# A change to a kernel

A Trainium2 kernel in raw Bass. Each change is traced through the code before it is run; then its result is given, and at the end why.

## The inputs

From the reference program:

~~~python
kernel_name = 'mk_lm_tower_d2_tok_ids512_r4_e5d470'
~~~

The reference program's inputs, by name, type and shape:

~~~text
x: int32 [128, 128]
L0_tok_conv_w: float32 [128, 8000, 3]
L0_attn_Wq: float32 [128, 128]
L0_attn_Wk: float32 [128, 128]
L0_attn_Wv: float32 [128, 128]
L0_attn_gn_weight: float32 [128]
L0_attn_gn_bias: float32 [128]
L0_ffn_gate_w: float32 [128, 8]
L0_ffn_gate_b: float32 [8]
L0_ffn_w1: float32 [8, 128, 512]
L0_ffn_b1: float32 [8, 512]
L0_ffn_w2: float32 [8, 512, 128]
L0_ffn_b2: float32 [8, 128]
L1_attn_wq: complex64 [8, 16, 16]
L1_attn_wk: complex64 [8, 16, 16]
L1_attn_wv: complex64 [8, 16, 16]
L1_attn_w1: complex64 [128, 128]
L1_attn_w2: complex64 [128, 128]
L1_attn_gn_scale: float32 [128]
L1_attn_gn_bias: float32 [128]
L1_ffn_gfc1_w: float32 [128, 128]
L1_ffn_gfc1_b: float32 [128]
L1_ffn_gfc2_w: float32 [8, 128]
L1_ffn_gfc2_b: float32 [8]
L1_ffn_W1: float32 [512, 128]
L1_ffn_b1: float32 [512]
L1_ffn_W2: float32 [128, 512]
L1_ffn_b2: float32 [128]
L1_ffn_ln_g: float32 [128]
L1_ffn_ln_b: float32 [128]
L1_ffn_tv_W1: float32 [8, 512, 128]
L1_ffn_tv_b1: float32 [8, 512]
L1_ffn_tv_W2: float32 [8, 128, 512]
L1_ffn_tv_b2: float32 [8, 128]
L1_ffn_tv_ln_g: float32 [8, 128]
L1_ffn_tv_ln_b: float32 [8, 128]
~~~

## The kernel

This version passes the check below. Parts that the changes do not touch are left out, as marked.

~~~python
from contextlib import ExitStack
import numpy as np
import concourse.bass as bass
from concourse import mybir
ALU = mybir.AluOpType
ACT = mybir.ActivationFunctionType
AX = mybir.AxisListType
F32 = mybir.dt.float32
I32 = mybir.dt.int32
U32 = mybir.dt.uint32
P = 128
T = 128
D = 128
NB = 128
GB = 4
GT = GB * T
NG = NB // GB
TAPS = 3
HEADS = 8
DH = D // HEADS
L = T // 2
# ... lines 22 to 26 left out
TILE = 512
LIST = NB * T + TILE
SLOTS = (2 * NB * T) // TILE + E - 1
SEQS = 16
PASSES = NB // SEQS
SPLIT = P // (E + 1)
ROWS = SPLIT * (E + 1)
# ... lines 34 to 36 left out
class Group:
    def __init__(self, n, par, turn):
        self.n, self.par, self.turn = n, par, turn
    def is_past(self, m):
        return not isinstance(self.n, int) or self.n >= m
    def after(self):
        return Group(self.n + 1, 1 - self.par, self.turn + self.par)
    def before(self):
        return Group(self.n - 1, 1 - self.par, self.turn - (1 - self.par))
HEAD = 4
def run_groups(eng, step, tail=2):
# ... lines 48 to 52 left out
    for n in range(NG - tail, NG):
        step(Group(n, n % 2, n // 2), {NG - 1: "last", NG - 2: "last but one"}.get(n, "near the end"))
def over(ap, shape):
    return ap.to_broadcast(shape)
def retention_phase(nc, h_all, w_all, pos_all, counts, sent_d, ids_d, table_d, wq_d, wqs_d, wkkv_d,
                    gn_w_d, gn_b_d, tabs_d, tabs_c_d, gate_w_d, gate_c_d):
    with ExitStack() as ctx:
        def sb(name, shape, dt=F32):
# ... lines 61 to 68 stand in the diff
        wq = sb("wq", [P, D])
        wqs = sb("wqs", [P, D])
        wkkv = sb("wkkv", [P, 3 * D])
        gn_w = sb("gn_w", [P, 1])
# ... lines 73 to 81 stand in the diff
        eps = sb("eps", [P, 1])
        lg = sb("lg", [P, GB, E])
# ... lines 84 to 97 left out
        rstd = sb("rstd", [P, GB])
        shift = sb("shift", [P, GB])
# ... lines 100 to 106 stand in the diff
        rstd_mid = sb("rstd_mid", [P, GB])
        xn_mid = sb("xn_mid", [P, 2, GB, D])
        xT_mid = sb("xT_mid", [P, GT])
# ... lines 110 to 112 left out
        xT = sb("xT", [P, 2, GT])
# ... lines 114 to 117 left out
        kvs = sb("kvs", [P, GB * HEADS])
        kstd = sb("kstd", [P, GB * HEADS])
        krs = sb("krs", [P, GB * HEADS])
        kn = sb("kn", [P, GB, D])
# ... lines 122 to 132 stand in the diff
        ids_ready = sem("ids_ready")
        tok_made = sem("tok_made")
        h_ready = sem("h_ready")
# ... lines 136 to 141 left out
        xT_ready = sem("xT_ready")
        k_full = sem("k_full")
        krot_ready = sem("krot_ready")
        v_ready = sem("v_ready")
# ... lines 146 to 153 left out
        k_turned = sem("k_turned")
        kT_ready = sem("kT_ready")
# ... lines 156 to 168 stand in the diff
        mid_std = sem("mid_std")
        mid_rstd = sem("mid_rstd")
# ... lines 171 to 174 left out
        mid_xT = sem("mid_xT")
        gated = sem("gated")
        lg_ready = sem("lg_ready")
# ... lines 178 to 183 left out
        placed = sem("placed")
        kept = sem("kept")
        pos_kept = sem("pos_kept")
        weights_step = sem("weights_step")
# ... lines 188 to 195 stand in the diff
            sp.dma_start(ids[:], ids_d).then_inc(ids_loaded, 16)
            sp.dma_start(tabs_c[:], tabs_c_d).then_inc(loaded, 16)
            sp.dma_start(tabs[:], tabs_d).then_inc(loaded, 16)
            sp.dma_start(wkkv[:], wkkv_d).then_inc(loaded, 16)
            sp.dma_start(wq[:], wq_d).then_inc(loaded, 16)
            sp.dma_start(wqs[:], wqs_d).then_inc(loaded, 16)
# ... lines 202 to 206 left out
        def _(pool):
            def take_ids(g):
                if g.is_past(2):
                    pool.wait_ge(h_ready, g.n - 1)
# ... lines 211 to 219 left out
            def scatter(g):
                pool.wait_ge(placed, g.n + 1)
# ... lines 222 to 265 left out
            for n in range(NG - 3, NG):
                scatter(Group(n, n % 2, n // 2))
            for i in range(2):
                pool.wait_ge(scattered[i], (NG // 2) * (2 * GB) * 16)
        @block.tensor
        def _(pe):
# ... lines 272 to 362 stand in the diff
                                 start=False, stop=True).then_inc(ranked, 1)
            def step(g, place):
                nxt = None if place == "last" else g.after()
                ahead = None if place in ("last", "last but one") else nxt.after()
                prev = None if place == "first" else g.before()
# ... lines 368 to 428 stand in the diff
            tok(g1)
            turn_x(g1)
            run_groups(pe, step)
        @block.scalar
        def _(act):
# ... lines 434 to 447 stand in the diff
            def normalise(g):
                act.wait_ge(shift_ready, g.n + 1)
                if g.is_past(1):
                    act.wait_ge(x_turned, g.n)
                for b in range(GB):
                    s = nc.scalar.activation(xn[:, b, :], h_all[:, bass.ds(g.n * GB + b, 1), :], ACT.Identity,
                                             scale=rstd[:, b:b + 1], bias=shift[:, b:b + 1])
                s.then_inc(xn_ready, 1)
            def mid_normalise(g):
# ... lines 457 to 459 left out
                for b in range(GB):
                    s = nc.scalar.activation(xn_mid[:, g.par, b, :], h_all[:, bass.ds(g.n * GB + b, 1), :],
                                             ACT.Identity, scale=rstd_mid[:, b:b + 1], bias=shift_mid[:, b:b + 1])
                s.then_inc(mid_xn, 1)
            def mid_ln_std(g):
                act.wait_ge(mid_mv, g.n + 1)
# ... lines 466 to 472 stand in the diff
                nc.scalar.activation(lg_all[:, at, :], lg[:], ACT.Copy)
                nc.scalar.activation(top_all[:, at, :], top[:, :, 0:2], ACT.Copy).then_inc(kept, 1)
            def k_square(g):
                act.wait_ge(kcen_ready, g.n + 1)
                nc.scalar.activation(ksq[:], kcen[:], ACT.Square).then_inc(ksq_ready, 1)
            def k_std(g):
# ... lines 479 to 490 stand in the diff
                ahead = None if place in ("last", "last but one") else nxt.after()
                prev = None if place == "first" else g.before()
# ... lines 493 to 521 stand in the diff
                    gate_keep(routed)
                    for left in (prev, g):
# ... lines 524 to 535 stand in the diff
            k_std(g0)
            k_copy(g0)
            ln_std(g1)
# ... lines 539 to 544 left out
            for k, sign in ((0, -1.0), (1, 1.0)):
                nc.scalar.activation(w_all[:, :, k], share[:], ACT.Sigmoid, scale=sign).then_inc(weights_step, 1)
        @block.vector
        def _(dve):
            v = nc.vector
            def heads(x):
# ... lines 551 to 567 stand in the diff
                    s = v.bn_stats(stats[:, b, :], h_all[:, bass.ds(g.n * GB + b, 1), :])
                s.then_inc(stats_ready, 1)
# ... lines 570 to 573 left out
            def ln_scale(g):
                dve.wait_ge(std_ready, g.n + 1)
                v.reciprocal(rstd[:], std[:]).then_inc(rstd_ready, 1)
                dve.wait_ge(rstd_ready, g.n + 1)
                v.scalar_tensor_tensor(out=shift[:], in0=mv[:, :, 0], scalar=-1.0, in1=rstd[:], op0=ALU.mult,
                                       op1=ALU.mult).then_inc(shift_ready, 1)
            def k_rotate(g, b):
# ... lines 581 to 594 stand in the diff
                v.tensor_reduce(ksum[:], heads(kx[:]), AX.X, ALU.add).then_inc(ksum_ready, 1)
                dve.wait_ge(ksum_ready, g.n + 1)
                v.scalar_tensor_tensor(
                    out=heads(kcen[:]), in0=over(ksum[:].unsqueeze(2), [P, GB * HEADS, DH]), scalar=-1.0 / DH,
                    in1=heads(kx[:]), op0=ALU.mult, op1=ALU.add).then_inc(kcen_ready, 1)
            def k_var(g):
                dve.wait_ge(ksq_ready, g.n + 1)
                v.tensor_reduce(kvs[:], heads(ksq[:]), AX.X, ALU.add).then_inc(kvs_ready, 1)
            def k_scale(g):
                dve.wait_ge(kstd_ready, g.n + 1)
                v.reciprocal(krs[:], kstd[:]).then_inc(krs_ready, 1)
                dve.wait_ge(krs_ready, g.n + 1)
                if g.is_past(1):
# ... lines 608 to 625 stand in the diff
            def mid_ln_stats(g):
                for b in range(GB):
                    s = v.bn_stats(stats_mid[:, b, :], h_all[:, bass.ds(g.n * GB + b, 1), :])
# ... lines 629 to 633 left out
            def mid_ln_scale(g):
# ... lines 635 to 639 left out
                v.scalar_tensor_tensor(out=shift_mid[:], in0=mv_mid[:, :, 0], scalar=-1.0, in1=rstd_mid[:],
                                       op0=ALU.mult, op1=ALU.mult).then_inc(mid_shift, 1)
            def gate_sum(g):
# ... lines 643 to 645 left out
                v.tensor_tensor(lg[:], route_bank[:, 0:GB * E].rearrange("p (b e) -> p b e", b=GB), gate_b,
                                ALU.add).then_inc(lg_ready, 1)
# ... lines 648 to 655 left out
            def choose(g):
# ... lines 657 to 664 left out
                v.tensor_tensor(both[:], one_hot[:, :, 0, :], one_hot[:, :, 1, :], ALU.add).then_inc(chosen_step, 1)
            def count(g):
                v.tensor_copy(taken[:, 0, :], taken[:, GB, :]).then_inc(chosen_step, 1)
                dve.wait_ge(chosen_step, g.n * 4 + 4)
                for b in range(GB):
                    v.tensor_tensor(taken[:, b + 1, :], taken[:, b, :], both[:, b, :], ALU.add).then_inc(counted, 1)
                    dve.wait_ge(counted, g.n * GB + (b + 1))
            def place_tokens(g):
                dve.wait_ge(ranked, g.n + 1)
                v.tensor_tensor(spot[:], route_bank[:, 0:GB * E].rearrange("p (b e) -> p b e", b=GB), region,
                                ALU.add).then_inc(place_step, 1)
# ... lines 676 to 680 left out
                v.tensor_reduce(pos_f[:], picked[:], AX.X, ALU.add).then_inc(place_step, 1)
# ... lines 682 to 685 left out
                v.tensor_copy(pos_cur[:, g.par, :, :], pos_f[:]).then_inc(placed, 1)
            def step(g, place):
                nxt = None if place == "last" else g.after()
                ahead = None if place in ("last", "last but one") else nxt.after()
# ... lines 690 to 756 stand in the diff
                    gate_sum(routed)
                if place == "last":
                    def rank(g):
                        dve.wait_ge(lg_ready, g.n + 1)
                        find_top(g)
                        dve.wait_ge(top_ready, g.n + 1)
# ... lines 763 to 775 stand in the diff
                    mid_mean_var(g)
# ... lines 777 to 779 left out
                    dve.wait_ge(ranked, NG + 1)
# ... lines 781 to 789 stand in the diff
            ln_stats(g0)
            dve.wait_ge(stats_ready, 1)
            mean_var(g0)
            ln_scale(g0)
            q_rotate(g0, 0)
# ... lines 795 to 801 stand in the diff
            h_sum(g1)
            dve.wait_ge(h_ready, 2)
# ... lines 804 to 806 left out
            ln_scale(g1)
            run_groups(dve, step)
            dve.wait_ge(kept, NG)
            largest = top_all[:, :, 0:1]
            v.tensor_tensor(lg_all[:], lg_all[:], over(largest, [P, NB, E]), ALU.subtract).then_inc(weights_step, 1)
            v.tensor_tensor(top_all[:, :, 1], top_all[:, :, 1], top_all[:, :, 0], ALU.subtract).then_inc(weights_step, 1)
            dve.wait_ge(weights_step, 4)
            v.tensor_reduce(exp_sum[:], lg_all[:], AX.X, ALU.add).then_inc(weights_step, 1)
# ... lines 815 to 817 left out
            v.scalar_tensor_tensor(out=share[:], in0=top_all[:, :, 1], scalar=-1.0, in1=exp_sum[:],
                                   op0=ALU.add, op1=ALU.mult).then_inc(weights_step, 1)
def experts_phase(nc, pos_all, counts, sent_d, done_d, pack_d, slot_d, ident_d):
    with ExitStack() as ctx:
        def sb(name, shape, dt=F32):
            return ctx.enter_context(nc.sbuf_tensor("b_" + name, shape, dt))
        def sem(name):
            return ctx.enter_context(nc.semaphore("b_" + name))
        J = TILE // P
        C = FF // P
        x_bank, y_bank, back_bank = (ctx.enter_context(nc.psum_tensor(f"b_bank{i}", [P, 512], F32)) for i in range(3))
        h_bank = [ctx.enter_context(nc.psum_tensor(f"b_hbank{i}", [P, 512], F32)) for i in range(C)]
        ident = sb("ident", [P, P])
# ... lines 831 to 836 left out
        before = sb("before", [P, SLOTS, E])
# ... lines 838 to 850 left out
        xT = sb("xT", [P, TILE])
# ... lines 852 to 863 left out
        xT_ready = sem("xT_ready")
# ... lines 865 to 938 left out
        def _(pe):
            def turn_x(s):
                pe.wait_ge(x_loaded[s.par], s.turn * 16 + 16)
                if s.is_past(1):
                    pe.wait_ge(xT_ready, s.n)
                for j in range(J):
                    m = nc.tensor.transpose(x_bank[:, j * P:(j + 1) * P], x[:, s.par, j, :], ident[:])
                m.then_inc(x_turned, 1)
# ... lines 947 to 1067 left out
def complex_retention_phase(nc, h_all, w_all, pos_all, done_d, wqk_d, wv_d, w1_d, w2_d, gn_d, decay_d, k_decay_d,
                            q_decay_d, blocks_d, ident_d, tv, tv_d, tv_loaded):
    with ExitStack() as ctx:
        def sb(name, shape, dt=F32):
            return ctx.enter_context(nc.sbuf_tensor("c_" + name, shape, dt))
        def sem(name):
            return ctx.enter_context(nc.semaphore("c_" + name))
        ps = [ctx.enter_context(nc.psum_tensor(f"c_bank{i}", [P, 512], F32)) for i in range(8)]
        score_bank, z_bank, post_bank, work = ps[0:4], ps[4], ps[5], ps[6:8]
# ... lines 1077 to 1084 left out
        decay = sb("decay", [P, 4, L])
# ... lines 1086 to 1088 left out
        ident = sb("ident", [P, P])
        eps = sb("eps", [P, 1])
        pair_mask, of_head = blocks[:, 0:32], (blocks[:, 32:33], blocks[:, 33:34])
        cur_pos = sb("cur_pos", [P, 2, GB, 2], U32)
        rows = sb("rows", [P, 2, GB, 2, D])
# ... lines 1094 to 1099 left out
        xn = sb("xn", [P, 2, GB, D])
        xT = sb("xT", [P, 2, GT])
# ... lines 1102 to 1107 left out
        masked = sb("masked", [P, 2, 4, 2, 2, 2, L])
# ... lines 1109 to 1121 left out
        h_ready = sem("h_ready")
# ... lines 1123 to 1129 left out
        q_ready = sem("q_ready")
# ... lines 1131 to 1134 left out
        v_ready = sem("v_ready")
        state_full = sem("state_full")
        state_ready = sem("state_ready")
        scored = sem("scored")
        mask_done = sem("mask_done")
# ... lines 1140 to 1214 left out
            def turn_x(g):
                pe.wait_ge(xn_ready, g.n + 1)
                if g.is_past(1):
                    pe.wait_ge(state_ready, g.n)
                for b in range(GB):
                    m = nc.tensor.transpose(work[0][:, b * T:(b + 1) * T], xn[:, g.par, b, :], ident[:])
                m.then_inc(x_turned, 1)
            def q_proj(g, i):
                if i == 0:
                    pe.wait_ge(x_copied, g.n * 3 + 1)
                    if g.is_past(1):
                        pe.wait_ge(v_ready, g.n * 2)
                else:
                    pe.wait_ge(x_copied, g.n * 3 + 3)
                nc.tensor.matmul(work[1 - i][:], bilinear[:, i, :], xT[:, g.par, :], start=True,
                                 stop=True).then_inc(q_full, 1)
            def gate(g, place):
                if place == "last":
                    pe.wait_ge(v_ready, g.n * 2 + 2)
                else:
                    pe.wait_ge(q_ready, g.n * 2 + 3)
                nc.tensor.matmul(work[1][:], w1[:], xT[:, g.par, :], start=True, stop=True).then_inc(gate_full, 1)
# ... lines 1237 to 1372 left out
            def ln_std(g):
                act.wait_ge(mv_ready, g.n + 1)
                nc.scalar.activation(std[:], mv[:, :, 1], ACT.Sqrt, bias=eps[:, 0:1]).then_inc(std_ready, 1)
# ... lines 1376 to 1404 left out
            def v_copy(g, i):
                act.wait_ge(v_full, g.n * 2 + i + 1)
                nc.scalar.activation(vx[:, g.par, 2 * i:2 * i + 2, :, :].rearrange("p b c d -> p (b c d)"),
                                     work[i][:], ACT.Copy).then_inc(v_ready, 1)
            def z_copy(g, p):
                act.wait_ge(z_full, g.n * 2 + p + 1)
                nc.scalar.activation(z[:, :, 2 * p:2 * p + 2, :], z_bank[:].rearrange("p (k i t) -> p k i t", k=2, i=2),
                                     ACT.Copy).then_inc(z_ready, 1)
# ... lines 1413 to 1489 left out
            def ln_scale(g):
                dve.wait_ge(std_ready, g.n + 1)
                if g.is_past(1):
                    dve.wait_ge(xn_ready, g.n)
                v.reciprocal(rstd[:], std[:]).then_inc(scale_step, 1)
                dve.wait_ge(scale_step, g.n * 2 + 1)
                v.scalar_tensor_tensor(out=shift[:], in0=mv[:, :, 0], scalar=-1.0, in1=rstd[:], op0=ALU.mult,
                                       op1=ALU.mult).then_inc(scale_step, 1)
            def mask(g, p, r):
                dve.wait_ge(scored, g.n * 8 + 4 * p + (r + 1))
                if r == 0 and g.is_past(1):
                    dve.wait_ge(z_full, g.n * 2 + p - 1)
                v.tensor_tensor(masked[:, p, r, :, :, :, :].rearrange("p i c k t -> p (i c k) t"),
                                score_bank[r][:].rearrange("p (x t) -> p x t", t=L),
                                over(decay[:, r:r + 1, :], [P, 8, L]), ALU.mult).then_inc(mask_done, 1)
# ... lines 1505 to 1611 left out
        rows = slice(DH * h, DH * h + DH)
# ... lines 1613 to 1619 left out
        def sb(name, shape, dt=F32):
            return ctx.enter_context(nc.sbuf_tensor("d_" + name, shape, dt))
        def sem(name):
            return ctx.enter_context(nc.semaphore("d_" + name))
        ps = [ctx.enter_context(nc.psum_tensor(f"d_bank{i}", [P, 512], F32)) for i in range(8)]
        h_bank, out_bank, turn_bank, gate_bank = (ps[0:2], ps[2:4]), ps[4:6], ps[6], ps[7]
# ... lines 1626 to 1628 left out
        ones = sb("ones", [E + 1, P])
# ... lines 1630 to 1634 left out
        diag = sb("diag", [ROWS, SPLIT])
        ident = sb("ident", [P, P])
# ... lines 1637 to 1641 left out
        xn = sb("xn", [P, GB, D])
        xT = sb("xT", [P, 2, SEQS, T])
# ... lines 1644 to 1657 left out
        consts = sem("consts")
# ... lines 1659 to 1667 left out
        xT_ready = sem("xT_ready")
# ... lines 1669 to 1678 left out
        out_full = sem("out_full")
# ... lines 1680 to 1765 left out
            def turn_x(q, i):
                pe.wait_ge(xn_ready, q.n * PG + (i + 1))
                if i or q.is_past(1):
                    pe.wait_ge(xT_ready, q.n * PG + i)
                for b in range(GB):
                    m = nc.tensor.transpose(turn_bank[:, b * T:(b + 1) * T], xn[:, b, :], ident[:])
                m.then_inc(x_turned, 1)
# ... lines 1773 to 2058 left out
def position_tables():
# ... lines 2060 to 2062 left out
    scale = scale_vec[None, :] ** (np.arange(T, dtype=f) / f(512.0))[:, None]
    inv_freq = (f(1.0) / f(10000.0) ** (np.arange(half, dtype=f) / f(half))).astype(f)
    angle = (np.arange(T, dtype=f)[:, None] * inv_freq[None, :]).astype(f)
    sin = np.repeat(np.sin(angle) * scale, 2, axis=-1) * np.where(np.arange(D) % 2 == 0, -1, 1)
    cos = np.repeat(np.cos(angle) * scale, 2, axis=-1)
    gap = np.arange(T)[None, :] - np.arange(T)[:, None]
    decay = np.where(gap >= 0, 0.9 ** np.maximum(gap, 0), 0.0)
    return np.stack([cos, sin, cos.T, sin.T, decay], axis=1).astype(f)
def shifts_and_masks():
# ... lines 2072 to 2077 stand in the diff
    return np.broadcast_to(rows[None, :, None, :], (P, 3, GB, E)).astype(np.float32)
def build(nc, a, out):
    sent = nc.dram_tensor("sent", (LIST * E + TILE * E, D), F32, kind="Internal").ap()
    done = nc.dram_tensor("done", (SLOTS * TILE, D), F32, kind="Internal").ap()
    ident = a["tabs_c"][:, 2 * P:3 * P]
    with ExitStack() as ctx:
        tv_loaded = ctx.enter_context(nc.semaphore("tv_loaded"))
        tv = ctx.enter_context(nc.sbuf_tensor("tv", [ROWS, 2, BLOCKS, P], F32))
        h_all = ctx.enter_context(nc.sbuf_tensor("h_all", [P, NB, D], F32))
# ... lines 2087 to 2141 left out
~~~

## The check

Each version is built for the chip and then run in the instruction-level simulator with its race detector on. The run must end, and the outputs must be finite and agree with the reference within bounds. A version can fail by a data race, a semaphore race, a deadlock, NaN or inf, wrong values, a read of memory that it has not written, or a refusal by the build. The simulator fills memory that was never written with NaN and refuses most reads of bytes that still belong to an earlier tile.

## Change 1, to the kernel above

~~~diff
--- before.py
+++ after.py
@@ -61,8 +61,8 @@
             return ctx.enter_context(nc.sbuf_tensor("a_" + name, shape, dt))
         def sem(name):
             return ctx.enter_context(nc.semaphore("a_" + name))
-        ps = [ctx.enter_context(nc.psum_tensor(f"a_bank{i}", [P, 512], F32)) for i in range(8)]
-        score_bank, out_bank, route_bank, x_bank, k_bank = ps[0:3], ps[3], ps[4], ps[5], ps[6:8]
+        score_banks = [ctx.enter_context(nc.psum_tensor(f"a_scores{i}", [P, 2, 512], F32)) for i in range(2)]
+        z_bank, route_bank, *work = (ctx.enter_context(nc.psum_tensor(f"a_bank{i}", [P, 512], F32)) for i in range(4))
         ids = sb("ids", [P, NB], U32)
         cur_ids = sb("cur_ids", [P, 2 * GB], U32)
         rows = sb("rows", [P, 2, GB, TAPS * D])
@@ -73,9 +73,9 @@
         gn_b = sb("gn_b", [P, 1])
         tabs = sb("tabs", [P, 5, D])
         cos_t, sin_t, cos_c, sin_c, decay = (tabs[:, i, :] for i in range(5))
-        tabs_c = sb("tabs_c", [P, 5 * P + 2])
-        shift_dn, shift_up, ident, earlier, ones = (tabs_c[:, i * P:(i + 1) * P] for i in range(5))
-        even_mask, odd_mask = tabs_c[:, 5 * P:5 * P + 1], tabs_c[:, 5 * P + 1:5 * P + 2]
+        tabs_c = sb("tabs_c", [P, 7 * P + 2])
+        shift_dn, shift_up, ident, earlier, ones, *only = (tabs_c[:, i * P:(i + 1) * P] for i in range(7))
+        of_head = (tabs_c[:, 7 * P:7 * P + 1], tabs_c[:, 7 * P + 1:7 * P + 2])
         gate_w = sb("gate_w", [P, E])
         gate_c = sb("gate_c", [P, 3, GB, E])
         gate_b, expert, region = (gate_c[:, i, :, :] for i in range(3))
@@ -100,7 +100,6 @@
         shift_mid = sb("shift_mid", [P, GB])
         k_parts = sb("k_parts", [P, GB, 2 * D])
         xn = sb("xn", [P, GB, D])
-        outT = sb("outT", [P, GT])
         stats_mid = sb("stats_mid", [P, GB, 6])
         mv_mid = sb("mv_mid", [P, GB, 2])
         std_mid = sb("std_mid", [P, GB])
@@ -122,11 +121,11 @@
         qa = sb("qa", [P, GT])
         qb = sb("qb", [P, GT])
         qx = sb("qx", [P, GT])
-        qsig = sb("qsig", [P, GT])
         qeo = sb("qeo", [P, 2, GB, 2, T])
         kT = sb("kT", [P, 2, GB, T])
-        vpad = sb("vpad", [P, 2, GB, HEADS // 2, 4, DH])
-        masked = sb("masked", [P, 4, 2, 2, T])
+        values_in = sb("values", [P, 2, GB, D])
+        masked = sb("masked", [P, 2, 4, 2, 2, T])
+        z = sb("z", [P, GB, 2, T])
         ids_loaded = sem("ids_loaded")
         loaded = sem("loaded")
         consts = sem("consts")
@@ -156,13 +155,13 @@
         q_full = sem("q_full")
         qrot_ready = sem("qrot_ready")
         qx_ready = sem("qx_ready")
-        qsig_ready = sem("qsig_ready")
         q_ready = sem("q_ready")
         scored = sem("scored")
         mask_done = sem("mask_done")
         pv_done = sem("pv_done")
-        outT_ready = sem("outT_ready")
-        out_turned = sem("out_turned")
+        z_copied = sem("z_copied")
+        out_kept = sem("out_kept")
+        out_full = sem("out_full")
         fin_done = sem("fin_done")
         mid_stats = sem("mid_stats")
         mid_mv = sem("mid_mv")
@@ -188,8 +187,6 @@
         gathered = [sem("gathered0"), sem("gathered1")]
         scattered = [sem("scattered0"), sem("scattered1")]
         LOADS = 9
-        def bank_user(u):
-            return u - 3 if u >= 2 else u - 2
         block = ctx.enter_context(nc.Block())
         @block.sync
         def _(sp):
@@ -272,91 +269,107 @@
             def tok(g):
                 pe.wait_ge(gathered[g.par], g.turn * (16 * GB) + 16 * GB)
                 if g.is_past(1):
-                    pe.wait_ge(xT_ready, g.n)
-                nc.tensor.matmul(x_bank[:], shift_dn, rows[:, g.par, :, 0:D], start=True, stop=False)
-                nc.tensor.matmul(x_bank[:], shift_up, rows[:, g.par, :, 2 * D:3 * D],
+                    pe.wait_ge(kT_ready, g.n)
+                nc.tensor.matmul(work[1][:], shift_dn, rows[:, g.par, :, 0:D], start=True, stop=False)
+                nc.tensor.matmul(work[1][:], shift_up, rows[:, g.par, :, 2 * D:3 * D],
                                  start=False, stop=True).then_inc(tok_made, 1)
-            def turn_x(g):
+            def turn_x(g, routed=None):
                 pe.wait_ge(xn_ready, g.n + 1)
-                for b in range(GB):
-                    m = nc.tensor.transpose(x_bank[:, b * T:(b + 1) * T], xn[:, b, :], ident)
+                if routed:
+                    pe.wait_ge(mid_xT, routed.n + 1)
+                elif g.is_past(1):
+                    pe.wait_ge(v_ready, g.n * GB - 1)
+                for b in range(GB):
+                    m = nc.tensor.transpose(work[0][:, b * T:(b + 1) * T], xn[:, b, :], ident)
                 m.then_inc(x_turned, 1)
-            def q_proj(g, i):
+            def q_proj(g, i, ahead):
                 if i == 0:
                     pe.wait_ge(xT_ready, g.n + 1)
-                    if g.is_past(1):
-                        pe.wait_ge(kT_ready, g.n)
-                elif g.is_past(1):
-                    pe.wait_ge(v_ready, g.n * GB)
-                nc.tensor.matmul(k_bank[i][:], (wq, wqs)[i][:], xT[:, g.par, :], start=True,
+                elif ahead:
+                    pe.wait_ge(h_ready, ahead.n + 1)
+                else:
+                    pe.wait_ge(kT_ready, g.n)
+                nc.tensor.matmul(work[i][:], (wq, wqs)[i][:], xT[:, g.par, :], start=True,
                                  stop=True).then_inc(q_full, 1)
             def kkv(g, b):
                 if b < 2:
                     pe.wait_ge(qrot_ready, g.n * 2 + (b + 1))
                 else:
                     pe.wait_ge(v_ready, g.n * GB + (b - 1))
-                nc.tensor.matmul(k_bank[b % 2][:, 0:3 * D], xT[:, g.par, b * T:(b + 1) * T], wkkv[:],
+                nc.tensor.matmul(work[b % 2][:, 0:3 * D], xT[:, g.par, b * T:(b + 1) * T], wkkv[:],
                                  start=True, stop=True).then_inc(k_full, 1)
             def turn_k(g):
                 pe.wait_ge(kn_ready, g.n + 1)
-                pe.wait_ge(v_ready, g.n * GB + 3)
-                for b in range(GB):
-                    m = nc.tensor.transpose(k_bank[0][:, b * T:(b + 1) * T], kn[:, b, :], ident)
+                pe.wait_ge(v_ready, g.n * GB + GB)
+                for b in range(GB):
+                    m = nc.tensor.transpose(work[1][:, b * T:(b + 1) * T], kn[:, b, :], ident)
                 m.then_inc(k_turned, 1)
-            def scores(g, u):
-                bp, r = u // 4, u % 4
-                if u == 0:
+            def scores(g, p):
+                if p == 0:
                     pe.wait_ge(q_ready, g.n + 1)
                     pe.wait_ge(kT_ready, g.n + 1)
-                if u >= 3 or g.is_past(1):
-                    pe.wait_ge(mask_done, g.n * 8 + (bank_user(u) + 1))
-                rr = slice(32 * r, 32 * r + 32)
+                if p or g.is_past(1):
+                    pe.wait_ge(mask_done, g.n * 4 + 2 * p)
                 for i in range(2):
-                    b = 2 * bp + i
-                    m = nc.tensor.matmul(score_bank[u % 3][:, i * 256:(i + 1) * 256], kT[rr, g.par, b, :],
-                                         qeo[rr, g.par, b, :, :], start=True, stop=True)
-                m.then_inc(scored, 1)
-            def pv(g, u):
-                bp, r = u // 4, u % 4
-                if u == 0:
+                    b = 2 * p + i
+                    for r in range(4):
+                        rr = slice(32 * r, 32 * r + 32)
+                        m = nc.tensor.matmul(score_banks[r // 2][:, r % 2, i * 256:(i + 1) * 256],
+                                             kT[rr, g.par, b, :], qeo[rr, g.par, b, :, :], start=True, stop=True)
+                        if i == 1:
+                            m.then_inc(scored, 1)
+            def values(g, p):
+                pe.wait_ge(mask_done, g.n * 4 + 2 * p + 2)
+                if p == 0:
                     pe.wait_ge(v_ready, g.n * GB + GB)
-                    if g.is_past(1):
-                        pe.wait_ge(outT_ready, g.n)
-                pe.wait_ge(mask_done, g.n * 8 + (u + 1))
+                if p or g.is_past(1):
+                    pe.wait_ge(z_copied, g.n * 2 + p)
                 for i in range(2):
-                    b = 2 * bp + i
+                    b = 2 * p + i
+                    for r in range(4):
+                        rr = slice(32 * r, 32 * r + 32)
+                        m = nc.tensor.matmul(z_bank[rr, i * 256:(i + 1) * 256], values_in[:, g.par, b, rr],
+                                             masked[:, p, r, i, :, :], start=True, stop=True)
+                m.then_inc(pv_done, 1)
+            def keep_x(g, routed, prev):
+                if routed:
+                    pe.wait_ge(lg_ready, routed.n + 1)
+                elif prev:
+                    pe.wait_ge(fin_done, prev.n + 1)
+                for b in range(GB):
+                    m = nc.tensor.matmul(route_bank[:, b * D:(b + 1) * D], xT[:, g.par, b * T:(b + 1) * T], ident,
+                                         start=(b == 0), stop=False)
+                m.then_inc(out_kept, 1)
+            def add_heads(g):
+                pe.wait_ge(z_copied, g.n * 2 + 2)
+                for b in range(GB):
                     for a in range(2):
-                        m = nc.tensor.matmul(
-                            out_bank[32 * r:32 * r + 32, b * T:(b + 1) * T],
-                            vpad[:, g.par, b, r, 2 * a:2 * a + 2, :], masked[:, u % 4, i, a, :],
-                            start=(a == 0), stop=(a == 1))
-                m.then_inc(pv_done, 1)
-            def turn_mid(g):
+                        m = nc.tensor.matmul(route_bank[:, b * D:(b + 1) * D], z[:, b, a, :], only[a],
+                                             start=False, stop=(a == 1 and b == GB - 1))
+                m.then_inc(out_full, 1)
+            def turn_mid(g, nxt):
                 pe.wait_ge(mid_xn, g.n + 1)
-                if isinstance(g.n, int) and g.n == NG - 1:
-                    pe.wait_ge(placed, NG - 1)
+                if nxt:
+                    pe.wait_ge(v_ready, nxt.n * GB + 3)
                 else:
-                    pe.wait_ge(fin_done, g.n + 2)
-                for b in range(GB):
-                    m = nc.tensor.transpose(route_bank[:, b * T:(b + 1) * T], xn_mid[:, g.par, b, :], ident)
+                    pe.wait_ge(xT_ready, NG)
+                    pe.wait_ge(mid_xT, g.n)
+                for b in range(GB):
+                    m = nc.tensor.transpose(work[0][:, b * T:(b + 1) * T], xn_mid[:, g.par, b, :], ident)
                 m.then_inc(mid_turned, 1)
-            def gate(g):
+            def gate(g, chosen, prev):
                 pe.wait_ge(mid_xT, g.n + 1)
+                if chosen:
+                    pe.wait_ge(placed, chosen.n + 1)
+                else:
+                    pe.wait_ge(fin_done, prev.n + 1)
                 for b in range(GB):
                     m = nc.tensor.matmul(route_bank[:, b * E:(b + 1) * E], xT_mid[:, b * T:(b + 1) * T],
                                          gate_w[:], start=True, stop=True)
                 m.then_inc(gated, 1)
-            def turn_out(g):
-                pe.wait_ge(outT_ready, g.n + 1)
-                if g.is_past(2):
-                    pe.wait_ge(placed, g.n - 1)
-                elif g.is_past(1):
-                    pe.wait_ge(fin_done, g.n)
-                for b in range(GB):
-                    m = nc.tensor.transpose(route_bank[:, b * T:(b + 1) * T], outT[:, b * T:(b + 1) * T], ident)
-                m.then_inc(out_turned, 1)
-            def rank_tokens(g):
+            def rank_tokens(g, finished):
                 pe.wait_ge(counted, g.n * GB + GB)
+                pe.wait_ge(fin_done, finished.n + 1)
                 pe.wait_ge(lg_ready, g.n + 1)
                 nc.tensor.matmul(route_bank[:, 0:GB * E], earlier, both[:], start=True, stop=False)
                 nc.tensor.matmul(route_bank[:, 0:GB * E], ones, taken[:, 0:GB, :],
@@ -368,61 +381,52 @@
                 routed = g.before().before() if g.is_past(2) else None
                 chosen = routed.before() if g.is_past(3) else None
                 scores(g, 0)
-                scores(g, 1)
-                if nxt:
-                    q_proj(nxt, 0)
-                    q_proj(nxt, 1)
-                scores(g, 2)
-                pv(g, 0)
-                if chosen:
-                    rank_tokens(chosen)
-                if nxt:
+                if ahead:
+                    tok(ahead)
+                if prev:
+                    values(prev, 1)
+                if nxt:
+                    q_proj(nxt, 0, ahead)
+                if prev:
+                    add_heads(prev)
+                if nxt:
+                    q_proj(nxt, 1, ahead)
                     kkv(nxt, 0)
                     kkv(nxt, 1)
-                scores(g, 3)
-                if ahead:
-                    tok(ahead)
+                if chosen:
+                    rank_tokens(chosen, prev)
                 if nxt:
                     kkv(nxt, 2)
                     kkv(nxt, 3)
-                if prev:
-                    turn_out(prev)
-                pv(g, 1)
-                scores(g, 4)
-                pv(g, 2)
-                scores(g, 5)
-                pv(g, 3)
-                scores(g, 6)
-                pv(g, 4)
                 if routed:
-                    turn_mid(routed)
-                scores(g, 7)
-                pv(g, 5)
+                    turn_mid(routed, nxt)
+                scores(g, 1)
+                values(g, 0)
                 if routed:
-                    gate(routed)
-                pv(g, 6)
+                    gate(routed, chosen, prev)
+                if ahead:
+                    turn_x(ahead, routed)
                 if nxt:
                     turn_k(nxt)
-                pv(g, 7)
-                if ahead:
-                    turn_x(ahead)
+                keep_x(g, routed, prev)
                 if place == "last":
-                    rank_tokens(routed)
-                    turn_out(g)
-                    for left in (prev, g):
-                        turn_mid(left)
-                        gate(left)
-                        rank_tokens(left)
+                    values(g, 1)
+                    add_heads(g)
+                    rank_tokens(routed, g)
+                    for left, before in ((prev, routed), (g, prev)):
+                        turn_mid(left, None)
+                        gate(left, before, None)
+                        rank_tokens(left, g)
                     pe.wait_ge(placed, NG)
                     nc.tensor.matmul(route_bank[:, 0:E], ones, taken[:, GB, :],
                                      start=True, stop=True).then_inc(ranked, 1)
             pe.wait_ge(loaded, 16 * LOADS)
-            pe.wait_ge(consts, 3)
+            pe.wait_ge(consts, 2)
             g0, g1 = Group(0, 0, 0), Group(1, 1, 0)
             tok(g0)
             turn_x(g0)
-            q_proj(g0, 0)
-            q_proj(g0, 1)
+            q_proj(g0, 0, g0)
+            q_proj(g0, 1, g0)
             for b in range(GB):
                 kkv(g0, b)
             turn_k(g0)
@@ -434,14 +438,20 @@
             def x_copy(g):
                 act.wait_ge(x_turned, g.n + 1)
                 if g.is_past(2):
-                    act.wait_ge(outT_ready, g.n - 1)
-                nc.scalar.activation(xT[:, g.par, :], x_bank[:], ACT.Copy).then_inc(xT_ready, 1)
+                    act.wait_ge(out_kept, g.n - 1)
+                nc.scalar.activation(xT[:, g.par, :], work[0][:], ACT.Copy).then_inc(xT_ready, 1)
             def v_copy(g, b):
                 act.wait_ge(krot_ready, g.n * GB + (b + 1))
-                nc.scalar.activation(
-                    vpad[:, g.par, b, :, 0:4:3, :],
-                    k_bank[b % 2][:, 2 * D:3 * D].rearrange("p (r a i) -> p r a i", r=4, a=2), ACT.Copy,
-                ).then_inc(v_ready, 1)
+                if b == 0 and g.is_past(2):
+                    act.wait_ge(pv_done, g.n * 2 - 2)
+                nc.scalar.activation(values_in[:, g.par, b, :], work[b % 2][:, 2 * D:3 * D],
+                                     ACT.Copy).then_inc(v_ready, 1)
+            def z_copy(g, p):
+                act.wait_ge(pv_done, g.n * 2 + p + 1)
+                if p == 0 and g.is_past(1):
+                    act.wait_ge(out_full, g.n)
+                nc.scalar.activation(z[:, 2 * p:2 * p + 2, :, :].rearrange("p b a t -> p (b a t)"), z_bank[:],
+                                     ACT.Copy).then_inc(z_copied, 1)
             def ln_std(g):
                 act.wait_ge(mv_ready, g.n + 1)
                 nc.scalar.activation(std[:], mv[:, :, 1], ACT.Sqrt, bias=eps[:, 0:1]).then_inc(std_ready, 1)
@@ -466,7 +476,7 @@
                 nc.scalar.activation(std_mid[:], mv_mid[:, :, 1], ACT.Sqrt, bias=eps[:, 0:1]).then_inc(mid_std, 1)
             def mid_copy(g):
                 act.wait_ge(mid_turned, g.n + 1)
-                nc.scalar.activation(xT_mid[:], route_bank[:], ACT.Copy).then_inc(mid_xT, 1)
+                nc.scalar.activation(xT_mid[:], work[0][:], ACT.Copy).then_inc(mid_xT, 1)
             def gate_keep(g):
                 act.wait_ge(top_ready, g.n + 1)
                 at = bass.ds(g.n * GB, GB)
@@ -479,12 +489,15 @@
                 act.wait_ge(kvs_ready, g.n + 1)
                 nc.scalar.activation(kstd[:], kvs[:], ACT.Sqrt, scale=1.0 / DH,
                                      bias=eps[:, 0:1]).then_inc(kstd_ready, 1)
-            def q_sigmoid(g):
+            def q_silu(g):
                 act.wait_ge(qx_ready, g.n + 1)
-                nc.scalar.activation(qsig[:], qx[:], ACT.Sigmoid).then_inc(qsig_ready, 1)
+                for a in range(2):
+                    m = nc.scalar.activation(qeo[:, g.par, :, a, :], qx[:].rearrange("p (b t) -> p b t", b=GB), ACT.Silu,
+                                             scale=of_head[a])
+                m.then_inc(q_ready, 1)
             def k_copy(g):
                 act.wait_ge(k_turned, g.n + 1)
-                nc.scalar.activation(kT[:, g.par, :, :], k_bank[0][:].rearrange("p (b t) -> p b t", b=GB),
+                nc.scalar.activation(kT[:, g.par, :, :], work[1][:].rearrange("p (b t) -> p b t", b=GB),
                                      ACT.Identity, scale=gn_w[:, 0:1], bias=gn_b[:, 0:1]).then_inc(kT_ready, 1)
             def step(g, place):
                 nxt = None if place == "last" else g.after()
@@ -493,29 +506,35 @@
                 routed = g.before().before() if g.is_past(2) else None
                 if nxt:
                     x_copy(nxt)
+                if prev:
+                    z_copy(prev, 1)
                 if g.is_past(3):
                     gate_keep(g.before().before().before())
                 if nxt:
-                    for b in range(GB):
-                        v_copy(nxt, b)
-                    q_sigmoid(nxt)
+                    v_copy(nxt, 0)
+                    v_copy(nxt, 1)
                 if routed:
                     mid_normalise(routed)
                 if nxt:
-                    k_square(nxt)
+                    v_copy(nxt, 2)
+                    v_copy(nxt, 3)
+                    q_silu(nxt)
+                if ahead:
+                    ln_std(ahead)
                 if routed:
                     mid_copy(routed)
-                if ahead:
-                    ln_std(ahead)
-                if nxt:
-                    k_std(nxt)
+                z_copy(g, 0)
                 if ahead:
                     normalise(ahead)
+                if nxt:
+                    k_square(nxt)
                 if prev:
                     mid_ln_std(prev)
                 if nxt:
+                    k_std(nxt)
                     k_copy(nxt)
                 if place == "last":
+                    z_copy(g, 1)
                     mid_normalise(prev)
                     mid_ln_std(g)
                     mid_normalise(g)
@@ -524,12 +543,12 @@
                         mid_copy(left)
                         gate_keep(left)
             act.wait_ge(loaded, 16 * LOADS)
-            act.wait_ge(consts, 3)
+            act.wait_ge(consts, 2)
             g0, g1 = Group(0, 0, 0), Group(1, 1, 0)
             ln_std(g0)
             normalise(g0)
             x_copy(g0)
-            q_sigmoid(g0)
+            q_silu(g0)
             for b in range(GB):
                 v_copy(g0, b)
             k_square(g0)
@@ -551,17 +570,17 @@
                 return x.rearrange("p b (h i) -> p (b h) i", h=HEADS)
             def of_group(g):
                 return bass.ds(g.n * GB, GB)
-            def mask(g, u):
-                dve.wait_ge(scored, g.n * 8 + (u + 1))
-                if u >= 4 or g.is_past(1):
-                    dve.wait_ge(pv_done, g.n * 8 + (u - 3))
+            def mask(g, p, i):
+                dve.wait_ge(scored, g.n * 8 + 4 * p + 2 * i + 2)
+                if i == 0 and g.is_past(1):
+                    dve.wait_ge(pv_done, g.n * 2 + p - 1)
                 v.tensor_tensor(
-                    masked[:, u % 4, :, :, :].rearrange("p i a t -> p (i a) t"),
-                    score_bank[u % 3][:].rearrange("p (x t) -> p x t", t=T),
-                    over(decay.unsqueeze(1), [P, 4, T]), ALU.mult).then_inc(mask_done, 1)
+                    masked[:, p, 2 * i:2 * i + 2, :, :, :].rearrange("p r b a t -> p (r b a) t"),
+                    score_banks[i][:].rearrange("p r (x t) -> p (r x) t", t=T),
+                    over(decay.unsqueeze(1), [P, 8, T]), ALU.mult).then_inc(mask_done, 1)
             def h_sum(g):
                 dve.wait_ge(tok_made, g.n + 1)
-                v.tensor_tensor(h_all[:, of_group(g), :], x_bank[:].rearrange("p (b d) -> p b d", b=GB),
+                v.tensor_tensor(h_all[:, of_group(g), :], work[1][:].rearrange("p (b d) -> p b d", b=GB),
                                 rows[:, g.par, :, D:2 * D], ALU.add).then_inc(h_ready, 1)
             def ln_stats(g):
                 for b in range(GB):
@@ -581,14 +600,14 @@
                 dve.wait_ge(k_full, g.n * GB + (b + 1))
                 if b == 0 and g.is_past(1):
                     dve.wait_ge(kx_ready, g.n)
-                v.tensor_tensor(k_parts[:, b, :], k_bank[b % 2][:, 0:2 * D], tabs[:, 0:2, :].rearrange("p a d -> p (a d)"),
+                v.tensor_tensor(k_parts[:, b, :], work[b % 2][:, 0:2 * D], tabs[:, 0:2, :].rearrange("p a d -> p (a d)"),
                                 ALU.mult).then_inc(krot_ready, 1)
             def q_rotate(g, i):
                 dve.wait_ge(q_full, g.n * 2 + (i + 1))
                 if i == 0 and g.is_past(1):
                     dve.wait_ge(qx_ready, g.n)
                 v.tensor_tensor(
-                    (qa, qb)[i][:].rearrange("p (b t) -> p b t", b=GB), k_bank[i][:].rearrange("p (b t) -> p b t", b=GB),
+                    (qa, qb)[i][:].rearrange("p (b t) -> p b t", b=GB), work[i][:].rearrange("p (b t) -> p b t", b=GB),
                     over((cos_c, sin_c)[i].unsqueeze(1), [P, GB, T]), ALU.mult).then_inc(qrot_ready, 1)
             def k_center(g):
                 dve.wait_ge(kx_ready, g.n + 1)
@@ -608,18 +627,8 @@
                     dve.wait_ge(kT_ready, g.n)
                 v.tensor_tensor(heads(kn[:]), heads(kcen[:]), over(krs[:].unsqueeze(2), [P, GB * HEADS, DH]),
                                 ALU.mult).then_inc(kn_ready, 1)
-            def q_silu(g):
-                dve.wait_ge(qsig_ready, g.n + 1)
-                for a, m in ((0, even_mask), (1, odd_mask)):
-                    s = v.scalar_tensor_tensor(
-                        out=qeo[:, g.par, :, a, :], in0=qx[:].rearrange("p (b t) -> p b t", b=GB), scalar=m,
-                        in1=qsig[:].rearrange("p (b t) -> p b t", b=GB), op0=ALU.mult, op1=ALU.mult)
-                s.then_inc(q_ready, 1)
-            def add_x(g):
-                dve.wait_ge(pv_done, g.n * 8 + 8)
-                v.tensor_tensor(outT[:], out_bank[:], xT[:, g.par, :], ALU.add).then_inc(outT_ready, 1)
             def finish(g):
-                dve.wait_ge(out_turned, g.n + 1)
+                dve.wait_ge(out_full, g.n + 1)
                 v.scalar_tensor_tensor(out=h_all[:, of_group(g), :], in0=route_bank[:].rearrange("p (b d) -> p b d", b=GB),
                                        scalar=0.0, in1=h_all[:, of_group(g), :],
                                        op0=ALU.max, op1=ALU.add).then_inc(fin_done, 1)
@@ -690,67 +699,59 @@
                 prev = None if place == "first" else g.before()
                 routed = g.before().before() if g.is_past(2) else None
                 chosen = routed.before() if g.is_past(3) else None
-                if prev:
-                    add_x(prev)
+                for i in range(2):
+                    mask(g, 0, i)
+                if ahead:
+                    h_sum(ahead)
                 if chosen:
                     dve.wait_ge(lg_ready, chosen.n + 1)
-                mask(g, 0)
+                if nxt:
+                    q_rotate(nxt, 0)
                 if chosen:
                     find_top(chosen)
                     dve.wait_ge(top_ready, chosen.n + 1)
-                mask(g, 1)
+                if nxt:
+                    q_rotate(nxt, 1)
                 if chosen:
                     find_index(chosen)
-                if nxt:
-                    q_rotate(nxt, 0)
+                if ahead:
+                    dve.wait_ge(h_ready, ahead.n + 1)
                 if chosen:
                     choose(chosen)
                     count(chosen)
-                if nxt:
-                    q_rotate(nxt, 1)
-                mask(g, 2)
-                if chosen:
-                    place_tokens(chosen)
-                if nxt:
-                    k_rotate(nxt, 0)
-                    k_rotate(nxt, 1)
-                mask(g, 3)
-                if ahead:
-                    h_sum(ahead)
-                if nxt:
-                    k_rotate(nxt, 2)
-                    k_rotate(nxt, 3)
                 if prev:
                     finish(prev)
                 if ahead:
-                    dve.wait_ge(h_ready, ahead.n + 1)
-                if prev:
-                    dve.wait_ge(fin_done, g.n)
-                mask(g, 4)
-                if ahead:
                     ln_stats(ahead)
                 if nxt:
-                    q_silu(nxt)
-                    k_center(nxt)
+                    k_rotate(nxt, 0)
+                    k_rotate(nxt, 1)
                 if ahead:
                     dve.wait_ge(stats_ready, ahead.n + 1)
-                mask(g, 5)
+                if nxt:
+                    k_rotate(nxt, 2)
+                    k_rotate(nxt, 3)
                 if ahead:
                     mean_var(ahead)
                 if prev:
+                    dve.wait_ge(fin_done, g.n)
+                for i in range(2):
+                    mask(g, 1, i)
+                if prev:
                     mid_ln_stats(prev)
-                if nxt:
-                    k_var(nxt)
+                if ahead:
+                    ln_scale(ahead)
+                if nxt:
+                    k_center(nxt)
                 if prev:
                     dve.wait_ge(mid_stats, g.n)
-                mask(g, 6)
-                if ahead:
-                    ln_scale(ahead)
-                if nxt:
-                    k_scale(nxt)
+                if chosen:
+                    place_tokens(chosen)
                 if prev:
                     mid_mean_var(prev)
-                mask(g, 7)
+                if nxt:
+                    k_var(nxt)
+                    k_scale(nxt)
                 if prev:
                     mid_ln_scale(prev)
                 if routed:
@@ -763,13 +764,13 @@
                         find_index(g)
                         choose(g)
                         count(g)
-                        place_tokens(g)
                     def route(g):
                         gate_sum(g)
                         rank(g)
+                        place_tokens(g)
                     rank(routed)
-                    add_x(g)
                     finish(g)
+                    place_tokens(routed)
                     dve.wait_ge(fin_done, NG)
                     mid_ln_stats(g)
                     dve.wait_ge(mid_stats, NG)
@@ -781,9 +782,8 @@
                     v.tensor_copy(counts[:], route_bank[:, 0:E]).then_inc(consts, 1)
             v.memset(eps[:], EPS).then_inc(consts, 1)
             v.memset(taken[:], 0.0).then_inc(consts, 1)
-            v.memset(vpad[:], 0.0).then_inc(consts, 1)
             dve.wait_ge(loaded, 16 * LOADS)
-            dve.wait_ge(consts, 3)
+            dve.wait_ge(consts, 2)
             g0, g1 = Group(0, 0, 0), Group(1, 1, 0)
             h_sum(g0)
             dve.wait_ge(h_ready, 1)
@@ -795,7 +795,6 @@
             q_rotate(g0, 1)
             for b in range(GB):
                 k_rotate(g0, b)
-            q_silu(g0)
             k_center(g0)
             k_var(g0)
             k_scale(g0)
@@ -2072,6 +2071,7 @@
     head = np.arange(D) // DH
     return np.concatenate([np.eye(T, k=1), np.eye(T, k=-1), np.eye(P),
                            np.triu(np.ones((T, T)), 1), np.ones((P, P)),
+                           np.diag(head % 2 == 0), np.diag(head % 2 == 1),
                            (head % 2 == 0)[:, None], (head % 2 == 1)[:, None]], axis=1).astype(np.float32)
 def gate_table(gate_b):
     rows = np.stack([gate_b, np.arange(E, dtype=np.float32), LIST * np.arange(E, dtype=np.float32)])
~~~

### Trace

1. The hunks in order.
 - PSUM: `score_banks` becomes two `[P, 2, 512]` tensors, and `z_bank`, `route_bank` and two `work` banks take the rest.
 - `tabs_c` grows to `7 * P + 2` columns, with `only` and `of_head` as new views.
 - `outT`, `qsig` and `vpad` go. `values_in` and `z` come, and `masked` doubles.
 - Semaphores `qsig_ready`, `outT_ready` and `out_turned` go. `z_copied`, `out_kept` and `out_full` come. `bank_user` goes.
 - PE: `tok`, `turn_x`, `q_proj`, `kkv` and `turn_k` move to `work`. `scores` is per pair, `pv` becomes `values`, and `keep_x` and `add_heads` replace `turn_out`. `turn_mid`, `gate` and `rank_tokens` get new waits. The step is reordered and `consts` is awaited at 2.
 - ACT: `x_copy`, `v_copy`, `mid_copy` and `k_copy` read `work`. `z_copy` is new, `q_silu` moves here, and the step is reordered.
 - DVE: `mask` covers two banks, `h_sum` and the rotates read `work`, `q_silu` and `add_x` go, the step is reordered and the `vpad` memset goes.
 - Host: `np.diag` twice in the table.

2. PSUM space: two score tensors of 2 × 2 KiB per partition are four banks, and `range(4)` adds four. That is 8 banks or 16 KiB, exactly what the Trainium skill's PSUM page gives. The starred unpack leaves `work` with two entries, and only `work[0]` and `work[1]` are indexed.

3. SBUF per partition: minus 2 KiB (`outT`), 2 KiB (`qsig`), 8 KiB (`vpad`) and 8 KiB (old `masked`); plus 16 KiB (`masked`), 4 KiB (`values_in`), 4 KiB (`z`) and 1 KiB (`tabs_c`). Net growth is 5 KiB. The total cannot be formed, because many allocations are left out.

4. Table: the host concatenation is five blocks of 128, two diagonals and two columns, giving 898 = `7 * P + 2`. `only` gets columns 640 to 895 and `of_head` gets 896 and 897. These bytes arrive by the `tabs_c` load under `loaded`, and PE, ACT and DVE wait `16 * LOADS`.

5. `consts`: two memsets remain, `eps` and `taken`, so 2 is reached. All three printed waits were lowered, so none stays at 3.

6. `q_silu` on ACT: `Silu` of `scale * qx` with `scale=of_head[a]` gives silu(qx) on the chosen heads and silu(0) = 0 elsewhere. The pointer scale is `[P, 1]` in SBUF and is legal. `q_ready` is raised once per group, on the second activation.

7. PE prologue. `tok(g0)` writes `work[1]` with no wait beyond `gathered`. `turn_x(g0)` writes `work[0]`. `q_proj(g0, 0, g0)` waits `xT_ready` 1 and `q_proj(g0, 1, g0)` waits `h_ready` 1, so `h_sum(g0)` has read `work[1]`. `kkv` b = 0, 1 wait `qrot_ready` 1, 2; b = 2, 3 wait `v_ready` 1, 2. `turn_k(g0)` waits `v_ready` 4 and rewrites `work[1]`. ACT's `k_copy(g0)` then raises `kT_ready` to 1.

8. `tok(g1)`: `g.is_past(1)` holds, so `pe.wait_ge(kT_ready, g.n)` asks for 1. `k_copy(g0)` has read `work[1]` by then, so the wait is met and does its job. `turn_x(g1)` has `routed=None` and asks for `v_ready` 3: `v_copy(g0, 2)`, the last reader of `work[0]`, is done. The prologue closes.

9. Step for group 0 on PE: nxt = 1, ahead = 2, prev = None. `scores(g, 0)` waits `q_ready` 1 and `kT_ready` 1, both available. Each row strip r writes its own bank (`score_banks[r // 2][:, r % 2, ...]`), so different row tiles never share a bank. `scored` reaches 4.

10. Next on PE is `tok(ahead)` with n = 2. Its wait is `pe.wait_ge(kT_ready, g.n)`, hence `kT_ready` >= 2. Question: who raises it from 1 to 2? The only printed increment is in `k_copy`, one per group, so the second is `k_copy(g1)`. That sits in ACT's step 0, as `k_copy(nxt)`, and waits `k_turned` 2.

11. `k_turned` reaches 2 only through `turn_k(g1)`. On PE that is `turn_k(nxt)` in the same step 0, printed after `tok(ahead)`, `q_proj(nxt, ...)`, all four `kkv(nxt, b)`, `scores(g, 1)`, `values(g, 0)` and `turn_x(ahead)`. PE issues its stream in program order, so the blocked `tok` stands in front of the instruction that would release it. The suspicion does not close.

12. Could an earlier increment supply the missing one? PE's printed prologue has a single `turn_k`, for g0. ACT's lines 539 to 544 are left out, but a second `k_copy` there would still need `k_turned` 2, which no PE instruction before the blocked wait raises. The old wait on `xT_ready` needed only `x_copy(nxt)` at the head of ACT's step, which depends on the prologue's `turn_x(g1)`; the new name moved the requirement to a later product of the same step.

13. A middle trip n gives the same relation: `tok` of n + 2 asks `kT_ready` n + 2, while the finished steps have raised it to n + 1 and `k_copy(n + 1)` depends on the later `turn_k`. It is therefore not an edge effect of the first trip.

14. The other engines at that point. DVE passes both `mask(g0, 0, i)` and stops in `h_sum(2)` at `tok_made` 3, with only 2 tokens made. ACT does `x_copy(g1)`, then stops in `v_copy(g1, 0)` on `krot_ready` 5, which needs `kkv(g1, 0)` from the stalled PE. Nothing else raises `kT_ready`.

15. Remaining places, briefly. `keep_x` opens `route_bank` with `first_mm` on b = 0, whose clear covers the bank, so later b overwrite and `add_heads` accumulates; `rank_tokens` waits `fin_done` and `gate` precedes `keep_x`, which waits `lg_ready`. `values` p waits `z_copied` `2 * n + p`, so `z_bank` is read first. In the last step `place_tokens(routed)` follows `finish(g)`, matching PE's order. No second fault appears, and none of these is reached beyond step 0.

16. Weighing: no race was found in the prologue or before the stall. The circular wait is certain on every schedule: `tok(2)` needs `kT_ready` 2, which needs `k_copy(1)`, which needs `turn_k(1)`, which is behind `tok(2)` on PE. The forecast is a deadlock in the first step.

Verdict before the run: it deadlocks (chance of passing: 3 in 100).

### Result

The version deadlocked.

~~~text
DeadlockException: Deadlock detected!
simulate(): machine quiescent with 51 timeline(s) still parked — deadlock:
  core 0 I-127: parked on SemWait { wait: SyncWait { sync_type: semaphore, id: 128, ant_name: Some("a_qrot_ready"), wait_mode: sem_ge_imm, wait_value: Some(4), wait_reg: None }, receive_overhead_ns: 8 }
  core 0 I-1541: parked on SemWait { wait: SyncWait { sync_type: semaphore, id: 115, ant_name: Some("a_krot_ready"), wait_mode: sem_ge_imm, wait_value: Some(5), wait_reg: None }, receive_overhead_ns: 8 }
  core 0 I-2158: parked on SemWait { wait: SyncWait { sync_type: semaphore, id: 105, ant_name: Some("a_tok_made"), wait_mode: sem_ge_imm, wait_value: Some(3), wait_reg: None }, receive_overhead_ns: 7 }
[cut]
~~~

## Trying a fix

Steps 10 to 14 found it. `a_tok_made` 3 is `h_sum` of group 2, and `a_krot_ready` 5 is `v_copy(g1, 0)`. From group 2 on, `tok` needs only `kT_ready` `g.n - 1`. The list is cut.

~~~diff
--- before.py
+++ after.py
@@ -269,5 +269,7 @@
             def tok(g):
                 pe.wait_ge(gathered[g.par], g.turn * (16 * GB) + 16 * GB)
-                if g.is_past(1):
+                if g.is_past(2):
+                    pe.wait_ge(kT_ready, g.n - 1)
+                elif g.is_past(1):
                     pe.wait_ge(kT_ready, g.n)
                 nc.tensor.matmul(work[1][:], shift_dn, rows[:, g.par, :, 0:D], start=True, stop=False)
~~~

In step g, `work[1]` was last filled by `turn_k(g)` and read by `k_copy(g)`, which raises `kT_ready` to g + 1, or `g.n - 1` as `tok(ahead)` counts. `scores(g, 0)` already waits for that count. `tok(g1)` keeps its wait of 1, because `turn_k(g0)` precedes it. The printed orders of the first four steps and the last step close. The remaining risk is the left-out Pool order against the moved `place_tokens`, and the SBUF total, though the build reached simulation. Chance of passing: 88 in 100.

The patched version passed the check.

The patched version passed, which confirms the cause and meets the doubts about left-out Pool code and SBUF space as far as the simulator goes; it was not run on a chip. The patch cures the fault. From group 2 on it adds no order, since `scores(g, 0)` already holds PE to the same count, and it gives up no part of the change. One sentence of the try does not hold for step 0: there `tok(g1)` filled `work[1]` last and `h_sum(g1)` read it. `tok(2)` is still ordered after that read, because `turn_x(g1)`, earlier on PE, waits for `xn_ready` 2, which `normalise(g1)` raises only after `h_sum(g1)` is done.

## Why change 1 failed

A wait on an in-order queue can be met only by increments that need nothing behind it on that queue; the Trainium skill's hang page names unsatisfiable waits as a cause of hangs. Before the change `tok` wrote `x_bank` and waited on `xT_ready`, raised by `x_copy` from a `turn_x` that PE had already issued. By the code a chip would hang too (not run).

The trace in hindsight. The forecast was right, and by the true cause. Steps 10 and 11 decided it, and step 14 foresaw two of the printed parked waits, those of DVE and ACT. Step 12 met left-out ACT lines but closed on `k_turned`, so it did not rest on them. The counts that mattered hold when recounted: `kT_ready` at 1 after the prologue and `scored` raised by 4 per pair. The patched version differs only in `tok` and passes, which agrees with step 15, where the places checked showed no second fault.

To carry over. When a wait changes its semaphore, its count or its place, check that enough increments to meet it can arrive without any instruction that stands behind it on the same engine's queue.
